# A change to a kernel

A Trainium2 kernel in raw Bass for eight cores. Each change is traced through the code before it is run; then its result is given, and at the end why.

## The inputs

From the reference program:

~~~python
kernel_name = 'mk_macaron_d1_jaxref_r4_82e7c3'
_drawn_inputs = setup_inputs
def setup_inputs(seed: int=0):
    np.random.seed(seed)
    _w = jnp.asarray
    def _L0_attn_setup():
        import jax, jax.numpy as jnp
        import numpy as np
        B, L, E, H = (1, 1024, 256, 16)
        D = E // H
        EPS = 1e-06
        key = jax.random.key(seed)
        k1, k2, k3 = jax.random.split(key, 3)
        x = jax.random.normal(k1, (B, L, E), dtype=jnp.float32)
        qkv_w = jax.random.normal(k2, (E, 3 * E), dtype=jnp.float32) / np.sqrt(E)
        qkv_b = jnp.zeros((3 * E,), dtype=jnp.float32)
        out_w = jax.random.normal(k3, (E, E), dtype=jnp.float32) / np.sqrt(E)
        out_b = jnp.zeros((E,), dtype=jnp.float32)
        return {'x': x, 'qkv_w': qkv_w, 'qkv_b': qkv_b, 'out_w': out_w, 'out_b': out_b}
    _L0_attn_in = _L0_attn_setup()
    def _L0_ffn_setup():
        import jax, jax.numpy as jnp
        import numpy as np
        DIM = 256
        HIDDEN = 768
        SCALE = 1.0 / 127.0
        def _dequant(w_int, dtype):
            return w_int.astype(dtype) * jnp.asarray(SCALE, dtype)
        key = jax.random.key(seed)
        k_x, k_g, k_u, k_d = jax.random.split(key, 4)
        x = jax.random.normal(k_x, (4, 512, DIM), dtype=jnp.float32)
        w_gate = jax.random.randint(k_g, (HIDDEN, DIM), -127, 128, dtype=jnp.int32)
        w_up = jax.random.randint(k_u, (HIDDEN, DIM), -127, 128, dtype=jnp.int32)
        w_down = jax.random.randint(k_d, (DIM, HIDDEN), -127, 128, dtype=jnp.int32)
        return {'x': x, 'w_gate': w_gate, 'w_up': w_up, 'w_down': w_down}
    _L0_ffn_in = _L0_ffn_setup()
    _d = {'L0_attn_x': _L0_attn_in['x'], 'L0_attn_qkv_w': _L0_attn_in['qkv_w'], 'L0_attn_qkv_b': _L0_attn_in['qkv_b'], 'L0_attn_out_w': _L0_attn_in['out_w'], 'L0_attn_out_b': _L0_attn_in['out_b'], 'L0_ffn_w_gate': _L0_ffn_in['w_gate'], 'L0_ffn_w_up': _L0_ffn_in['w_up'], 'L0_ffn_w_down': _L0_ffn_in['w_down']}
    _x0 = _d['L0_attn_x']
    _d['L0_attn_x'] = jax.random.normal(jax.random.fold_in(jax.random.key(seed), 1), (8, 1024, 256), dtype=_x0.dtype)
    del _x0
    return _d
def setup_inputs(seed=0):
    import zlib
    import numpy as np
    out = dict(_drawn_inputs(seed))
    spreads = {'L0_attn_qkv_b': (0.0, 2.0), 'L0_attn_out_b': (0.0, 2.0)}
    factors = {'L0_attn_qkv_w': 24.792, 'L0_attn_out_w': 8.0}
    for name, (base, spread) in spreads.items():
        noise = np.random.default_rng([zlib.crc32(name.encode()), seed]).standard_normal(out[name].shape)
        drawn = base * np.exp(spread * noise) if base else spread * noise
        out[name] = jnp.asarray(drawn.astype(out[name].dtype))
    for name, factor in factors.items():
        out[name] = (out[name] * factor).astype(out[name].dtype)
    return out
~~~

## The kernel

This version passes the check below. Parts that the changes do not touch are left out, as marked.

~~~python
from contextlib import ExitStack
import concourse.bass as bass
from concourse import mybir
FP32 = mybir.dt.float32
FP16 = mybir.dt.float16
I32 = mybir.dt.int32
ALU = mybir.AluOpType
ACT = mybir.ActivationFunctionType
AX = mybir.AxisListType
CORES = 8
P = 128
L, E, H = 1024, 256, 16
D = E // H
F = 768
HALF = L // 2
T = HALF // P
PAIR = 2 * P
SUB = P // 2
GROUP = 32
KE = E // P
KF = F // P
# ... lines 22 to 28 left out
LIMITS = ((128.0, 0.0), (128.0, 0.0), (128.0, 0.0), (16.0, 2.0 ** -6), (16.0, 2.0 ** -6), (4096.0, 0.0))
NL = len(LIMITS)
GATE, UP = 0, 1
# ... lines 32 to 43 stand in the diff
N_LN = 6
N_GU = 2 * NS
N_DN = 8
N_CH = 2 * T
N_SUB = 2 * N_CH
N_PROJ = 8
N_VP = 4
def build(nc, x, w_gate, w_up, w_down, w_qkv, b_cols, b_v, w_out, b_out, out):
    x_t = x.rearrange("(h t p) e -> h p t e", h=2, p=P)
    out_t = out.rearrange("(h t p) e -> h p t e", h=2, p=P)
    with ExitStack() as ctx:
        def sb(name, shape, dt=FP32):
            return ctx.enter_context(nc.sbuf_tensor(name, shape, dt))
        def sem(name):
            return ctx.enter_context(nc.semaphore(name))
        ps = ctx.enter_context(nc.psum_tensor("ps", [P, 8, 512], FP32))
# ... lines 60 to 66 left out
        bqk_up = sb("bqk_up", [P, 4])
        bv = sb("bv", [P, E])
        bo = sb("bo", [P, E])
        ident = sb("ident", [P, P])
# ... lines 71 to 82 left out
        ones = sb("ones", [P, HALF])
# ... lines 84 to 98 left out
        within = sb("within", [1, 2 * NL])
        use_split = sb("use_split", [1, 1], I32)
        spare_act = sb("spare_act", [P, 1])
# ... lines 102 to 108 stand in the diff
        mean2 = sb("mean2", [P, T])
        gap = sb("gap", [P, T])
# ... lines 111 to 115 left out
        silu = sb("silu", [P, 2, HALF])
        hT = sb("hT", [P, 2, KF, HALF])
        h32 = sb("h32", [P, 2, HALF])
# ... lines 119 to 131 stand in the diff
        no_state = sb("no_state", [P, GROUP])
        den = sb("den", [P, T, GROUP])
        den_tok = sb("den_tok", [P, T, GROUP])
        rden_tok = sb("rden_tok", [P, T, H])
# ... lines 136 to 141 stand in the diff
        oT16 = oT[:, :, :].bitcast(FP16).rearrange("p k (s n) -> p k s n", s=2)
        gate_up_loaded = [[sem(f"w_{name}_loaded_{i}") for i in range(2)] for name in ("gate", "up")]
# ... lines 144 to 150 left out
        consts_ready = sem("consts_ready")
# ... lines 152 to 168 left out
        xn_ready = sem("xn_ready")
# ... lines 170 to 174 left out
        silu_done = sem("silu_done")
        h_done = sem("h_done")
# ... lines 177 to 179 left out
        res_done = sem("res_done")
        xb_done = sem("xb_done")
        proj_done = sem("proj_done")
        relu_done = sem("relu_done")
        min_done = sem("min_done")
        elu_done = sem("elu_done")
        kq_done = sem("kq_done")
        vp_done = sem("vp_done")
        v_done = sem("v_done")
        kt_done = sem("kt_done")
        ktok_done = sem("ktok_done")
        qz_done = sem("qz_done")
        kcum_done = sem("kcum_done")
        z_done = sem("z_done")
        den_done = sem("den_done")
        den_copied = sem("den_copied")
        rden_ready = sem("rden_ready")
        s_done = sem("s_done")
        masked = sem("masked")
# ... lines 199 to 212 left out
        res2_done = sem("res2_done")
# ... lines 214 to 221 left out
        def v_pair(keys, t, f, g):
            return v_tok[keys, t, f * 8 + 2 * g:f * 8 + 2 * g + 2, 0:D]
        def v_padded(keys, t, h):
            flat = v_tok[keys, t].rearrange("p h d -> p (h d)")
            at = 2 * D * h - D * (h % 2)
            return flat[:, at:at + 2 * D]
# ... lines 228 to 263 left out
        def _(pool):
            nc.gpsimd.memset(zeros16[:, :], 0.0).then_inc(zeros_ready, 1)
            nc.gpsimd.memset(minus_half[:, :], -0.5)
# ... lines 267 to 289 stand in the diff
                        s = n % NS
                        pool.wait_ge(h_hi_done, b * N_GU + (n + 1))
                        nc.gpsimd.tensor_tensor(hT16[:, s // KF, s % KF, 1, :], h32[:, n % 2, :],
                                                hT16[:, s // KF, s % KF, 0, :], ALU.subtract).then_inc(h_lo_done, 1)
            def lo_of_o(split, b, n):
                if split:
                    tok = slice(n % T * P, n % T * P + P)
                    pool.wait_ge(o_hi_done, b * N_CH + (n + 1))
                    nc.gpsimd.tensor_tensor(oT16[:, :, 1, tok], o32[:, :, tok], oT16[:, :, 0, tok],
                                            ALU.subtract).then_inc(o_lo_done, 1)
            def program(split, b):
                ln = b * N_LN
                pow_rstd(ln + 1)
                lo_of_h(split, b, (0,))
# ... lines 304 to 326 stand in the diff
                lo_of_h(split, b, range(18, 2 * NS - 1))
            program(True, 0)
            again_unless_within(pool, program)
        @block.scalar
        def _(act):
            def float16_of(j, i):
# ... lines 333 to 335 left out
                nc.scalar.activation(w16[:, :, cols], w[:, :, cols].bitcast(I32), ACT.Copy).then_inc(ready, 1)
# ... lines 337 to 340 left out
            def copy_xt(split, h, at):
                for i in range(2):
                    tok = slice(i * PAIR, i * PAIR + PAIR)
                    dst = xT16[:, h, :, 0, tok] if split else xT[:, h, :, tok]
                    act.wait_ge(xt_done, 2 * (at - 1) + i + 1)
                    nc.scalar.activation(dst, ps[:, XT_BANK[(at - 1) % N_LN] + i, :].rearrange("p (k n) -> p k n", k=KE),
                                         ACT.Copy).then_inc(xt_copied, 1)
            def gate(split, b, steps):
                for n in steps:
                    s = n % NS
                    act.wait_ge(gate_done, b * N_GU + (n + 1))
                    act.wait_ge(h_done, b * N_GU + (n - 1 + 2))
                    nc.scalar.activation(silu[:, n % 2, :], ps[:, GATE, :], ACT.Silu,
                                         scale=W_SCALE / XN_UP).then_inc(silu_done, 1)
                    if split:
# ... lines 356 to 365 stand in the diff
                        nc.scalar.activation(elu_m[:, 0, :], src, ACT.Relu, bias=minus_bqk[:, j:j + 1],
                                             scale=-c_att).then_inc(relu_done, 1)
                    else:
                        act.wait_ge(min_done, b * 4 + (2 * h + j // 2 + 1))
                    nc.scalar.activation(elu_r[:, j % 2, :], src, ACT.Relu, bias=bqk[:, j:j + 1], scale=c_att)
                    if j % 2 == 0:
# ... lines 372 to 386 stand in the diff
                if h:
                    act.wait_ge(state_done, b * 2 + h)
                for a in range(2):
                    for v in range(2):
                        last = nc.scalar.activation(
# ... lines 392 to 394 left out
                last.then_inc(kv_done, 1)
            def copy_den(b, h):
                act.wait_ge(den_done, b * 2 + (h + 1))
                nc.scalar.activation(den[:, :, :], ps[:, DEN, 0:P].rearrange("p (c i) -> p c i", i=GROUP), ACT.Identity,
                                     bias=den_eps[:, 0:1]).then_inc(den_copied, 1)
            def repeat_rden(b, h):
                act.wait_ge(rtok_done, b * 2 + (h + 1))
                nc.scalar.activation(rden_rep[:, :, :],
                                     rden_tok[:, :, :].rearrange("p c h -> p (c h)").unsqueeze(2).broadcast_to([P, T * H, D]),
                                     ACT.Copy).then_inc(rrep_done, 1)
            def copy_rden(split, b, h):
# ... lines 406 to 412 stand in the diff
                    tok = slice(n % T * P, n % T * P + P)
                    act.wait_ge(o_done, b * N_CH + (n + 1))
                    nc.scalar.activation(oT16[:, :, 0, tok], o32[:, :, tok], ACT.Copy).then_inc(o_hi_done, 1)
            def load_table(func):
                nc.scalar.activation(spare_act[:, 0:1], zero[:, 0:1], func)
            def program(split, b):
# ... lines 419 to 422 left out
                gate(split, b, (0, 1, 2))
                if split:
                    hi_of_attention_weights()
                gate(split, b, (3,))
# ... lines 427 to 447 stand in the diff
                copy_den(b, 1)
                repeat_rden(b, 1)
# ... lines 450 to 468 left out
        def _(dve):
# ... lines 470 to 494 left out
            def ln_apply(src, at):
                dve.wait_ge(rstd_ready, at)
                if at > 1:
                    dve.wait_ge(xt_done, 2 * (at - 1))
                for t in range(T):
                    last = nc.vector.tensor_scalar(xn[:, t, :], src[:, t, :], mean[:, t:t + 1],
                                                   rstd[:, t:t + 1], ALU.subtract, ALU.mult)
                    if t % 2:
                        last.then_inc(xn_ready, 1)
# ... lines 504 to 520 left out
            def last_lo_of_h(split, b, n):
                if split:
                    s = n % NS
                    dve.wait_ge(h_hi_done, b * N_GU + (n + 1))
                    dve.wait_ge(h_lo_done, b * N_GU + (n + 2))
                    nc.vector.tensor_tensor(hT16[:, s // KF, s % KF, 1, :], h32[:, n % 2, :],
                                            hT16[:, s // KF, s % KF, 0, :], ALU.subtract).then_inc(h_lo_done, 1)
            def residual(split, b, ffn, h):
                for i in range(2):
                    src = (xr if ffn else xin)[:, h, 2 * i:2 * i + 2, :]
                    dve.wait_ge(dn_done, b * N_DN + (4 * ffn + 2 * h + i + 1))
                    nc.vector.scalar_tensor_tensor(out=xr[:, h, 2 * i:2 * i + 2, :],
                                                   in0=ps[:, DOWN + i, :].rearrange("p (t e) -> p t e", t=2),
                                                   scalar=0.5 * W_SCALE / (H_UP if split else 1.0), in1=src,
# ... lines 535 to 544 stand in the diff
                c_att = 1.0 / (XN_UP * (W_UP if split else 1.0))
# ... lines 546 to 552 stand in the diff
                last.then_inc(v_done, 1)
            def scan(b, h):
                for f in range(KE):
# ... lines 556 to 569 stand in the diff
                if h:
                    first = kv[:, :, :, :, 0:1].rearrange("p f v e m -> p (f v e) m")
# ... lines 572 to 574 left out
                nc.vector.tensor_tensor_scan(state[:, h].rearrange("p f x m -> p (f x m)"),
                                             resume[:, :, :].rearrange("p x m -> p (x m)"),
                                             kv[:, :, :, :, :].rearrange("p f v e m -> p (f v e m)"),
                                             0.0, ALU.mult, ALU.add).then_inc(state_done, 1)
# ... lines 579 to 584 left out
            def normalise(split, b, n):
                tok = slice(n % T * P, n % T * P + P)
                dve.wait_ge(rden_ready, b * 4 + (n // 2 + 1))
                dve.wait_ge(pv_done, b * N_CH + (n // T + 1) * T)
                nc.vector.tensor_tensor(
                    (o32 if split else oT)[:, :, tok].rearrange("p f (a q) -> p a f q", a=2),
                    ps[:, NUM:NUM + 2, n % T * P:n % T * P + P].rearrange("p a (f q) -> p a f q", f=KE),
                    rden[:, n % T].rearrange("p f (a q) -> p a f q", a=2), ALU.mult).then_inc(o_done, 1)
            def attention_residual(split, b, h):
                dve.wait_ge(xb_done, b * 2 + (h + 1))
                for i in range(2):
                    dve.wait_ge(op_done, b * N_VP + (2 * h + i + 1))
# ... lines 597 to 603 stand in the diff
                for q in range(4):
                    rows = slice(GROUP * q, GROUP * q + GROUP)
                    nc.vector.memset(quad[rows, :], float(GROUP * q))
                    nc.vector.memset(quad_sub[rows, :], float(GROUP * (q % 2)))
                dve.wait_ge(index_steps, 1)
                nc.vector.tensor_tensor_scan(iota[:, :], row_ones[:, :], row_ones[:, :], 0.0,
                                             ALU.mult, ALU.add).then_inc(index_steps, 1)
                dve.wait_ge(index_steps, 2)
                nc.vector.transpose(in_quad[:, :], iota[:, 0:GROUP]).then_inc(index_steps, 1)
# ... lines 613 to 631 left out
            def biases(split, b):
# ... lines 633 to 635 left out
                nc.vector.tensor_scalar(bqk_up[:, :], bqk[:, :], XN_UP * (W_UP if split else 1.0), None,
                                        ALU.mult).then_inc(bqk_up_ready, 1)
# ... lines 638 to 644 left out
            def compare_with_limits():
                dve.wait_ge(hits_counted, 1)
# ... lines 647 to 665 stand in the diff
            for i, (most, fewest) in enumerate(LIMITS):
                nc.vector.memset(upper[:, i:i + 1], most)
# ... lines 668 to 677 left out
            def program(split, b):
                ln = b * N_LN
                def step(*ns):
                    for n in ns:
                        gate_times_up(split, b, n)
# ... lines 683 to 709 left out
                residual(split, b, 0, 0)
                own(res_done, b * N_DN + 2 + 2)
                ln_stats(xr[:, 0], ln + 3)
                step(7)
# ... lines 714 to 757 stand in the diff
                own(res2_done, b * 4 + 4)
                ln_stats(xr[:, 1], ln + 6)
                step(16)
                ln_apply(xr[:, 1], ln + 6)
# ... lines 762 to 789 left out
        def _(pe):
            HI, LO = 0, 1
            pairs = ((HI, HI), (HI, LO), (LO, HI))
            def product(dst, terms):
                for i, (stationary, moving) in enumerate(terms):
                    last = nc.tensor.matmul(dst, stationary, moving, start=(i == 0), stop=(i == len(terms) - 1))
                return last
            def keep_clock(bank, count):
                for _ in range(count):
                    nc.tensor.matmul(ps[:, bank, :], zeros16[:, 0:P], zeros16[:, :], start=True, stop=True)
            def transpose_xn(at):
                for i in range(2):
                    pe.wait_ge(xn_ready, 2 * (at - 1) + i + 1)
                    for f in range(KE):
                        for t in (2 * i, 2 * i + 1):
                            col = f * PAIR + (t % 2) * P
                            last = nc.tensor.transpose(ps[:, XT_BANK[(at - 1) % N_LN] + i, col:col + P],
                                                       xn[:, t, f * P:f * P + P], ident[:, :])
                    last.then_inc(xt_done, 1)
            def wait_xt(split, at):
                pe.wait_ge(xt_copied, 2 * at)
                if split:
                    pe.wait_ge(xt_lo_done, 2 * at)
            def gate_up(split, b, n, parts=(0, 1)):
                h, m = divmod(n % NS, KF)
                cols = slice(m * P, m * P + P)
                for j in parts:
# ... lines 817 to 821 left out
                    else:
                        w = (wg, wu)[j]
                        terms = [(w[:, k, cols], xT[:, h, k, :]) for k in range(KE)]
# ... lines 825 to 831 left out
            def down(split, b, *steps):
                for n in steps:
# ... lines 834 to 838 left out
                    for i in range(2):
                        if k == 0:
                            pe.wait_ge(res_done, b * N_DN + (4 * ffn + 2 * h + i - 1 + 2))
                        for t in (2 * i, 2 * i + 1):
                            tok = slice(t * P, t * P + P)
                            dst = ps[:, DOWN + i, (t % 2) * E:(t % 2) * E + E]
                            parts = [hT16[:, h, k, r, tok] for r in (HI, LO)] if split else [hT[:, h, k, tok]]
                            for r, part in enumerate(parts):
                                last = nc.tensor.matmul(dst, part, (wd16 if split else wd)[:, k, :],
                                                        start=(k == 0 and r == 0 and t % 2 == 0), stop=(k == KF - 1),
# ... lines 849 to 869 stand in the diff
                        if split:
                            terms = [(xT16[:, h, k, s, tok], wqkv16[:, k, r, 2 * E:3 * E])
                                     for k in range(KE) for s, r in pairs]
                        else:
                            terms = [(xT[:, h, k, tok], wqkv[:, k, 2 * E:3 * E]) for k in range(KE)]
                        last = product(ps[:, V_BANK[h] + i, (t % 2) * E:(t % 2) * E + E], terms)
                    last.then_inc(vp_done, 1)
            def transpose_k(b, h):
                pe.wait_ge(kq_done, b * N_PROJ + (4 * h + 4 + 2))
                for i in range(2):
                    pe.wait_ge(v_done, b * N_VP + (2 * h + i + 1))
# ... lines 881 to 894 stand in the diff
                    for g in (2 * i, 2 * i + 1):
                        rows = slice(GROUP * g, GROUP * g + GROUP)
# ... lines 897 to 904 stand in the diff
                pe.wait_ge(ktok_done, b * N_VP + (2 * h + 2))
                if h:
                    pe.wait_ge(o_done, b * N_CH + T)
                for c in range(T):
                    for f in range(KE):
                        for g in range(4):
                            rows = slice(GROUP * g, GROUP * g + GROUP)
                            col = f * P + GROUP * g
                            at = (c * KE + f) * GROUP
# ... lines 914 to 920 stand in the diff
                pe.wait_ge(state_done, b * 2 + (h + 1))
                for c in range(T):
                    for f in range(KE):
                        for a in range(2):
                            at = c * P + a * SUB
                            m = 2 * c + a
                            for g in range(4):
                                rows = slice(GROUP * g, GROUP * g + GROUP)
                                if m:
                                    before = state[rows, h, f, :, m - 1]
# ... lines 931 to 937 stand in the diff
                c = n % T
                if c == 0:
                    pe.wait_ge(past_done, b * 2 + (n // T + 1))
                pe.wait_ge(masked, b * N_CH + (n + 1))
                for f in range(KE):
                    col = c * P + f * SUB
                    for v in range(2):
                        for g in range(4):
# ... lines 946 to 978 stand in the diff
                        pe.wait_ge(o_lo_done if split else o_done, b * N_CH + (T * h + t + 1))
                        if split:
                            terms = [(oT16[:, f, s, tok], wo16[:, f, r, :]) for f in range(KE) for s, r in pairs]
                        else:
                            terms = [(oT[:, f, tok], wo[:, f, :]) for f in range(KE)]
                        last = product(ps[:, OUT_BANK[h] + i, (t % 2) * E:(t % 2) * E + E], terms)
                    last.then_inc(op_done, 1)
            def program(split, b):
# ... lines 987 to 1006 left out
                gate_up(split, b, 7)
                gate_up(split, b, 8)
                down(split, b, 6)
# ... lines 1010 to 1078 stand in the diff
                down(split, b, 13)
                output(split, b, 1)
                gate_up(split, b, 15)
# ... lines 1082 to 1133 left out
~~~

## The check

Each version is built for the chip and then run in the instruction-level simulator with its race detector on. The run must end, and the outputs must be finite and agree with the reference within bounds. A version can fail by a data race, a semaphore race, a deadlock, NaN or inf, wrong values, a read of memory that it has not written, or a refusal by the build. The simulator fills memory that was never written with NaN and refuses most reads of bytes that still belong to an earlier tile. The race detector takes semaphore waits and drains, with what follows from them, as order. Queue order serves between TensorE's matmuls and transposes, except in the row-tile case below; on another engine it does not order a compute instruction's write after an earlier compute instruction's read, whatever the distance. It also counts as data races, when nothing orders them, two engines on one PSUM bank and 32-partition quadrant, reads included; two matmuls from different row tiles of one tiling mode into one bank and quadrant; and two Pool instructions in which different Q7 cores both read or both write the same 16 partitions, the cores being counted from each operand's start partition. A wait on an engine's compute instruction covers its earlier compute instructions. Most reads of SBUF or PSUM bytes last written under another tensor's name are refused, padding included.

## Change 1, to the kernel above

~~~diff
--- before.py
+++ after.py
@@ -32,12 +32,12 @@
 DOWN = 2
 SC = 4
 NUM = 6
-XT_BANK = (SC, SC, SC, DOWN, DOWN, SC)
-PROJ_BANK = (GATE, UP, SC, SC + 1)
-SC_BANK = (SC, SC, SC, SC, SC, DOWN, SC, SC)
-DEN = GATE
-V_BANK = (NUM, DOWN)
-OUT_BANK = (DOWN, SC)
+XT_BANK = (SC, SC, SC, DOWN, GATE, SC)
+PROJ_BANK = ((GATE, UP, SC, SC + 1), (GATE, UP, DOWN, DOWN + 1))
+DEN = DOWN
+V_BANK = (NUM, GATE)
+KT_BANK = (NUM, DOWN)
+OUT_BANK = (GATE, SC)
 WARM = (26, 3, 4, 4, 5, 4)
 NS = 2 * KF
 PARTS = (slice(0, 2 * P), slice(2 * P, F))
@@ -102,7 +102,6 @@
         spare = sb("spare", [P, 10])
         xin = sb("xin", [P, 2, T, E])
         xr = sb("xr", [P, 2, T, E])
-        xb = sb("xb", [P, 2, T, E])
         xn = sb("xn", [P, T, E])
         xT = sb("xT", [P, 2, KE, HALF])
         stats = sb("stats", [P, T, 6])
@@ -119,13 +118,10 @@
         elu_m = sb("elu_m", [P, 2, HALF])
         elu_e = sb("elu_e", [P, 2, HALF])
         elu_r = sb("elu_r", [P, 2, HALF])
-        kT = sb("kT", [P, KE, HALF])
-        qT = sb("qT", [P, KE, HALF])
-        qz = sb("qz", [P, KE, 2, HALF])
+        qz = sb("qz", [P, 2, KE, 2, HALF])
         kcum = sb("kcum", [P, 2, KE, HALF])
-        z = sb("z", [P, KE, HALF])
         k_tok = sb("k_tok", [P, T, E])
-        v_tok = sb("v_tok", [P, T, H, 2 * D])
+        v_tok = sb("v_tok", [P, 2 * T, H, 2 * D])
         scores = sb("scores", [P, 3, 2, 2, KE, 2, SUB])
         kv = sb("kv", [P, KE, 2, D, 2 * T])
         state = sb("state", [P, 2, KE, GROUP, 2 * T])
@@ -136,6 +132,9 @@
         rden = sb("rden", [P, T, KE, P])
         oT = sb("oT", [P, KE, HALF])
         o32 = sb("o32", [P, KE, HALF])
+        kT = hT[:, :, 0:KE]
+        qT = hT[:, :, KE:2 * KE]
+        z = hT[:, :, 2 * KE:3 * KE]
         rden_rep = elu_m[:, :, :].rearrange("p j n -> p (j n)").rearrange("p (x d) -> p x d", d=D)
         xT16 = xT[:, :, :, :].bitcast(FP16).rearrange("p h k (s n) -> p h k s n", s=2)
         hT16 = hT[:, :, :, :].bitcast(FP16).rearrange("p h k (s n) -> p h k s n", s=2)
@@ -267,23 +266,25 @@
             nc.gpsimd.memset(den_eps[:, :], DEN_EPS)
             nc.gpsimd.memset(zero[:, :], 0.0).then_inc(consts_ready, 1)
             nc.gpsimd.memset(ones[:, :], 1.0)
-            nc.gpsimd.memset(v_tok[:, :, :, :], 0.0).then_inc(consts_ready, 1)
+            nc.gpsimd.memset(v_tok[:, 0:T], 0.0)
+            nc.gpsimd.memset(v_tok[:, T:2 * T], 0.0).then_inc(consts_ready, 1)
             pool.wait_ge(consts_ready, 1)
             def pow_rstd(at):
                 pool.wait_ge(var_ready, at)
                 nc.gpsimd.tensor_tensor(rstd[:, :], var_eps[:, :], minus_half[:, :], ALU.pow).then_inc(rstd_ready, 1)
             def add_b_out(b, h):
-                pool.wait_ge(res_done, b * N_DN + (2 * h + 2 + 2))
-                nc.gpsimd.tensor_tensor(xb[:, h], xr[:, h], bo[:, :].unsqueeze(1).broadcast_to([P, T, E]),
+                pool.wait_ge(xn_ready, 2 * (b * N_LN + h + 3))
+                nc.gpsimd.tensor_tensor(xr[:, h], xr[:, h], bo[:, :].unsqueeze(1).broadcast_to([P, T, E]),
                                         ALU.add).then_inc(xb_done, 1)
-            def attention_in(b, h):
+            def second_heads(b, h):
                 for f in range(KE):
                     pool.wait_ge(kq_done, b * N_PROJ + (4 * h + f + 1 + 2))
-                    nc.gpsimd.tensor_tensor(qz[:, f, 1, :], qT[:, f, :],
+                    nc.gpsimd.tensor_tensor(qz[:, h, f, 1, :], qT[:, h, f, :],
                                             parity[:, 1:2].broadcast_to([P, HALF]), ALU.mult).then_inc(qz_done, 1)
+            def head_sums(b, h):
                 for f in range(KE):
                     pool.wait_ge(kcum_done, b * 4 + (2 * h + f + 1))
-                    nc.gpsimd.tensor_tensor(z[:, f, :], qT[:, f, :], kcum[:, h, f, :], ALU.mult).then_inc(z_done, 1)
+                    nc.gpsimd.tensor_tensor(z[:, h, f, :], qT[:, h, f, :], kcum[:, h, f, :], ALU.mult).then_inc(z_done, 1)
             def lo_of_h(split, b, steps):
                 if split:
                     for n in steps:
@@ -304,23 +305,20 @@
                 pow_rstd(ln + 2)
                 lo_of_h(split, b, range(1, 7))
                 pow_rstd(ln + 3)
-                lo_of_h(split, b, (7, 8, 9, 10))
-                attention_in(b, 0)
+                lo_of_h(split, b, range(7, 12))
+                second_heads(b, 0)
+                head_sums(b, 0)
+                pow_rstd(ln + 4)
                 add_b_out(b, 0)
-                lo_of_h(split, b, (11,))
-                pow_rstd(ln + 4)
-                lo_of_o(split, b, 0)
-                lo_of_o(split, b, 1)
-                lo_of_o(split, b, 2)
-                lo_of_o(split, b, 3)
-                attention_in(b, 1)
+                for n in range(T):
+                    lo_of_o(split, b, n)
+                second_heads(b, 1)
                 pow_rstd(ln + 5)
+                head_sums(b, 1)
                 add_b_out(b, 1)
                 lo_of_h(split, b, (12, 13))
-                lo_of_o(split, b, 4)
-                lo_of_o(split, b, 5)
-                lo_of_o(split, b, 6)
-                lo_of_o(split, b, 7)
+                for n in range(T, 2 * T):
+                    lo_of_o(split, b, n)
                 lo_of_h(split, b, (14, 15))
                 pow_rstd(ln + 6)
                 lo_of_h(split, b, (16,))
@@ -356,10 +354,10 @@
                         act.wait_ge(h_done, b * N_GU + (n + 1 + 2))
                         nc.scalar.activation(hT16[:, s // KF, s % KF, 0, :], h32[:, n % 2, :],
                                              ACT.Copy).then_inc(h_hi_done, 1)
-            def elu_parts(split, b, h):
+            def elu_parts(split, b, h, js=range(4)):
                 c_att = 1.0 / (XN_UP * (W_UP if split else 1.0))
-                for j in range(4):
-                    src = ps[:, PROJ_BANK[j], :]
+                for j in js:
+                    src = ps[:, PROJ_BANK[h][j], :]
                     act.wait_ge(proj_done, b * N_PROJ + (4 * h + j + 1))
                     act.wait_ge(kq_done, b * N_PROJ + (4 * h + j - 1 + 2))
                     if j % 2 == 0:
@@ -372,15 +370,17 @@
                         act.wait_ge(relu_done, b * 4 + (2 * h + j // 2 + 1))
                     nc.scalar.activation(elu_e[:, j % 2, :], elu_m[:, j % 2, :], ACT.Exp,
                                          scale=c_att if j % 2 else -1.0).then_inc(elu_done, 1)
-                for f in range(KE):
+                for f in js:
+                    if f >= KE:
+                        continue
                     act.wait_ge(kq_done, b * N_PROJ + (4 * h + f + 1 + 2))
-                    nc.scalar.activation(qz[:, f, 0, :], qT[:, f, :], ACT.Copy,
+                    nc.scalar.activation(qz[:, h, f, 0, :], qT[:, h, f, :], ACT.Copy,
                                          scale=parity[:, 0:1]).then_inc(qz_done, 1)
             def copy_k(b, h):
                 for i in range(2):
                     act.wait_ge(kt_done, b * N_VP + (2 * h + i + 1))
                     nc.scalar.activation(k_tok[:, 2 * i:2 * i + 2, :],
-                                         ps[:, V_BANK[h] + i, :].rearrange("p (t e) -> p t e", t=2),
+                                         ps[:, KT_BANK[h] + i, :].rearrange("p (t e) -> p t e", t=2),
                                          ACT.Copy).then_inc(ktok_done, 1)
             def copy_kv(b, h):
                 act.wait_ge(ku_done, b * 2 + (h + 1))
@@ -406,7 +406,7 @@
                 for i in range(2):
                     act.wait_ge(spread_done, b * 4 + (2 * h + i + 1))
                     nc.scalar.activation(rden[:, 2 * i:2 * i + 2],
-                                         ps[:, GATE + i, :].rearrange("p (c f q) -> p c f q", c=2, f=KE),
+                                         ps[:, DEN + i, :].rearrange("p (c f q) -> p c f q", c=2, f=KE),
                                          ACT.Copy, scale=O_UP if split else 1.0).then_inc(rden_ready, 1)
             def hi_of_o(split, b, n):
                 if split:
@@ -427,21 +427,19 @@
                 copy_xt(split, 1, ln + 2)
                 gate(split, b, range(4, 9))
                 copy_xt(split, 0, ln + 3)
-                gate(split, b, (9, 10))
+                gate(split, b, (9, 10, 11))
                 load_table(ACT.Exp)
                 elu_parts(split, b, 0)
-                load_table(ACT.Silu)
-                gate(split, b, (11,))
                 copy_k(b, 0)
                 copy_kv(b, 0)
-                load_table(ACT.Exp)
                 copy_den(b, 0)
+                repeat_rden(b, 0)
                 copy_xt(split, 1, ln + 4)
-                repeat_rden(b, 0)
                 copy_rden(split, b, 0)
+                elu_parts(split, b, 1, (0, 1))
                 for n in range(T):
                     hi_of_o(split, b, n)
-                elu_parts(split, b, 1)
+                elu_parts(split, b, 1, (2, 3))
                 load_table(ACT.Silu)
                 copy_k(b, 1)
                 copy_kv(b, 1)
@@ -535,10 +533,10 @@
                                                    op0=ALU.mult, op1=ALU.add).then_inc(res_done, 1)
             def min_of(b, h, j):
                 dve.wait_ge(proj_done, b * N_PROJ + (4 * h + j + 1))
-                nc.vector.tensor_scalar(elu_m[:, 1, :], ps[:, PROJ_BANK[j], :], bqk_up[:, j:j + 1], 0.0,
+                nc.vector.tensor_scalar(elu_m[:, 1, :], ps[:, PROJ_BANK[h][j], :], bqk_up[:, j:j + 1], 0.0,
                                         ALU.add, ALU.min).then_inc(min_done, 1)
             def q_or_k(b, h, j):
-                dst = (qT, kT)[j // 2][:, j % 2, :]
+                dst = (qT, kT)[j // 2][:, h, j % 2, :]
                 dve.wait_ge(elu_done, b * N_PROJ + (4 * h + j + 1))
                 nc.vector.tensor_tensor(dst, elu_e[:, j % 2, :], elu_r[:, j % 2, :], ALU.add).then_inc(kq_done, 1)
             def v_bank(split, b, h, i):
@@ -546,7 +544,7 @@
                 dve.wait_ge(vp_done, b * N_VP + (2 * h + i + 1))
                 for t in (2 * i, 2 * i + 1):
                     last = nc.vector.scalar_tensor_tensor(
-                        out=v_tok[:, t, :, 0:D],
+                        out=v_tok[:, T * h + t, :, 0:D],
                         in0=ps[:, V_BANK[h] + i, (t % 2) * E:(t % 2) * E + E].rearrange("p (h d) -> p h d", d=D),
                         scalar=c_att, in1=bv[:, :].rearrange("p (h d) -> p h d", d=D),
                         op0=ALU.mult, op1=ALU.add)
@@ -556,14 +554,14 @@
                     dve.wait_ge(kq_done, b * N_PROJ + (4 * h + 2 + f + 1 + 2))
                     if h:
                         dve.wait_ge(kcum_done, b * 4 + (f + 1))
-                    nc.vector.tensor_tensor_scan(kcum[:, h, f, :], ones[:, :], kT[:, f, :],
+                    nc.vector.tensor_tensor_scan(kcum[:, h, f, :], ones[:, :], kT[:, h, f, :],
                                                  kcum[:, 0, f, HALF - 1:HALF] if h else 0.0,
                                                  ALU.mult, ALU.add).then_inc(kcum_done, 1)
             def mask(b, n):
                 dve.wait_ge(s_done, b * 2 * N_CH + (2 * n + 2))
                 nc.vector.tensor_tensor(
                     scores[:, n % 3].rearrange("p w g f v q -> p (w g f v) q"),
-                    ps[:, SC_BANK[n]:SC_BANK[n] + 2, :].rearrange("p w (x q) -> p (w x) q", q=SUB),
+                    ps[:, SC:SC + 2, :].rearrange("p w (x q) -> p (w x) q", q=SUB),
                     causal_sub[:, :].unsqueeze(1).broadcast_to([P, H, SUB]), ALU.mult).then_inc(masked, 1)
             def states(b, h):
                 dve.wait_ge(kv_done, b * 2 + (h + 1))
@@ -597,7 +595,7 @@
                     nc.vector.scalar_tensor_tensor(out=xr[:, h, 2 * i:2 * i + 2, :],
                                                    in0=ps[:, OUT_BANK[h] + i, :].rearrange("p (t e) -> p t e", t=2),
                                                    scalar=1.0 / (O_UP * W_UP) if split else 1.0,
-                                                   in1=xb[:, h, 2 * i:2 * i + 2, :],
+                                                   in1=xr[:, h, 2 * i:2 * i + 2, :],
                                                    op0=ALU.mult, op1=ALU.add).then_inc(res2_done, 1)
             def identity():
                 nc.vector.memset(row_ones[:, :], 1.0).then_inc(index_steps, 1)
@@ -647,19 +645,19 @@
                 nc.vector.tensor_tensor(within[:, :], ps[0:1, NUM, 0:2 * NL], needed[:, :], ALU.is_ge).then_inc(check_steps, 1)
                 dve.wait_ge(check_steps, 2)
                 nc.vector.tensor_reduce(use_split[:, :], within[:, :], AX.X, ALU.min).then_inc(branch_ready, 1)
-            def projections_out(split, b, h):
+            def queries_out(b, h):
                 q_or_k(b, h, 0)
-                dve.wait_ge(consts_ready, 2)
                 dve.wait_ge(bqk_up_ready, b + 1)
                 min_of(b, h, 1)
                 q_or_k(b, h, 1)
+            def keys_out(b, h):
                 min_of(b, h, 3)
                 q_or_k(b, h, 2)
                 q_or_k(b, h, 3)
-            def values_and_scan(split, b, h):
+            def values_out(split, b, h):
+                dve.wait_ge(consts_ready, 2)
                 v_bank(split, b, h, 0)
                 v_bank(split, b, h, 1)
-                scan(b, h)
             def own(sem_, count):
                 dve.wait_ge(sem_, count)
             nc.vector.memset(no_state[:, :], 0.0)
@@ -714,44 +712,43 @@
                 ln_apply(xr[:, 0], ln + 3)
                 step(8)
                 lo_of_xt(split, 0, ln + 3)
-                step(9, 10)
-                projections_out(split, b, 0)
-                values_and_scan(split, b, 0)
-                step(11)
+                step(9, 10, 11)
+                queries_out(b, 0)
+                keys_out(b, 0)
+                values_out(split, b, 0)
+                scan(b, 0)
+                residual(split, b, 0, 1)
+                own(res_done, b * N_DN + 4 + 2)
                 mask(b, 0)
-                residual(split, b, 0, 1)
+                ln_stats(xr[:, 1], ln + 4)
                 states(b, 0)
-                own(res_done, b * N_DN + 4 + 2)
-                ln_stats(xr[:, 1], ln + 4)
                 mask(b, 1)
                 ln_apply(xr[:, 1], ln + 4)
                 reciprocals(b, 0)
                 mask(b, 2)
                 lo_of_xt(split, 1, ln + 4)
                 mask(b, 3)
-                normalise(split, b, 0)
-                normalise(split, b, 1)
-                normalise(split, b, 2)
-                normalise(split, b, 3)
-                projections_out(split, b, 1)
+                queries_out(b, 1)
+                for n in range(T):
+                    normalise(split, b, n)
+                keys_out(b, 1)
+                values_out(split, b, 1)
+                scan(b, 1)
                 attention_residual(split, b, 0)
                 own(res2_done, b * 4 + 2)
+                mask(b, 4)
                 ln_stats(xr[:, 0], ln + 5)
-                values_and_scan(split, b, 1)
-                mask(b, 4)
-                ln_apply(xr[:, 0], ln + 5)
                 states(b, 1)
                 mask(b, 5)
+                ln_apply(xr[:, 0], ln + 5)
                 reciprocals(b, 1)
+                mask(b, 6)
                 lo_of_xt(split, 0, ln + 5)
-                mask(b, 6)
+                mask(b, 7)
                 step(12)
-                mask(b, 7)
                 step(13)
-                normalise(split, b, 4)
-                normalise(split, b, 5)
-                normalise(split, b, 6)
-                normalise(split, b, 7)
+                for n in range(T, 2 * T):
+                    normalise(split, b, n)
                 step(14)
                 attention_residual(split, b, 1)
                 step(15)
@@ -849,21 +846,24 @@
                                                         skip_group_check=True)
                         if k == KF - 1:
                             last.then_inc(dn_done, 1)
-            def project_qk(split, b, h):
-                last_step = KF + 4 if h == 0 else NS - 1
-                for j in range(4):
+            def project_qk(split, b, h, js=range(4)):
+                for j in js:
                     col = j * P
                     if split:
                         terms = [(wqkv16[:, k, s, col:col + P], xT16[:, h, k, r, :])
                                  for k in range(KE) for s, r in pairs]
                     else:
                         terms = [(wqkv[:, k, col:col + P], xT[:, h, k, :]) for k in range(KE)]
-                    if j == 0:
-                        pe.wait_ge(silu_done, b * N_GU + last_step + 1)
-                    if j == 1:
-                        pe.wait_ge(h_done, b * N_GU + last_step + 1 + 2)
-                    product(ps[:, PROJ_BANK[j], :], terms).then_inc(proj_done, 1)
+                    if h == 0 and j == 0:
+                        pe.wait_ge(silu_done, b * N_GU + NS)
+                    if h == 0 and j == 1:
+                        pe.wait_ge(h_done, b * N_GU + NS + 2)
+                    if h == 1 and j == 2:
+                        pe.wait_ge(rden_ready, b * 4 + 2)
+                    product(ps[:, PROJ_BANK[h][j], :], terms).then_inc(proj_done, 1)
             def project_v(split, b, h):
+                if h:
+                    pe.wait_ge(kq_done, b * N_PROJ + (4 * h + 2 + 2))
                 for i in range(2):
                     for t in (2 * i, 2 * i + 1):
                         tok = slice(t * P, t * P + P)
@@ -881,14 +881,15 @@
                     for t in (2 * i, 2 * i + 1):
                         for f in range(KE):
                             col = (t % 2) * E + f * P
-                            last = nc.tensor.transpose(ps[:, V_BANK[h] + i, col:col + P],
-                                                       kT[:, f, t * P:t * P + P], ident[:, :])
+                            last = nc.tensor.transpose(ps[:, KT_BANK[h] + i, col:col + P],
+                                                       kT[:, h, f, t * P:t * P + P], ident[:, :])
                     last.then_inc(kt_done, 1)
             def score(b, n, i):
                 if i == 0 and n % T == 0:
+                    pe.wait_ge(kq_done, b * N_PROJ + (4 * (n // T) + 4 + 2))
                     pe.wait_ge(qz_done, b * 8 + (4 * (n // T) + 4))
                 if i == 0 and n > 0:
-                    pe.wait_ge(masked, b * N_CH + (0, 1, 2, 3, 4, 4, 5, 7)[n])
+                    pe.wait_ge(masked, b * N_CH + n)
                 if i == 1:
                     pe.wait_ge(s_done, b * 2 * N_CH + (2 * n + 1))
                 for f in range(KE):
@@ -897,8 +898,8 @@
                         col = i * KE * P + f * P
                         for a in range(2):
                             at = n % T * P + a * SUB
-                            last = nc.tensor.matmul(ps[a * SUB:a * SUB + SUB, SC_BANK[n] + g % 2, col:col + P],
-                                                    kT[rows, f, at:at + SUB], qz[rows, f, :, at:at + SUB],
+                            last = nc.tensor.matmul(ps[a * SUB:a * SUB + SUB, SC + g % 2, col:col + P],
+                                                    kT[rows, n // T, f, at:at + SUB], qz[rows, n // T, f, :, at:at + SUB],
                                                     start=True, stop=True)
                 last.then_inc(s_done, 1)
             def key_values(b, h):
@@ -914,7 +915,7 @@
                             for a in range(2):
                                 keys = slice(a * SUB, a * SUB + SUB)
                                 last = nc.tensor.matmul(ps[rows, NUM + a, at:at + GROUP],
-                                                        k_tok[keys, c, col:col + GROUP], v_pair(keys, c, f, g),
+                                                        k_tok[keys, c, col:col + GROUP], v_pair(keys, T * h + c, f, g),
                                                         start=True, stop=True)
                 last.then_inc(ku_done, 1)
             def past(b, h):
@@ -931,7 +932,7 @@
                                 else:
                                     before = state[rows, 0, f, :, 2 * T - 1] if h else no_state[rows, :]
                                 last = nc.tensor.matmul(ps[rows, NUM + a, c * P + f * SUB:c * P + f * SUB + SUB],
-                                                        before, qT[rows, f, at:at + SUB],
+                                                        before, qT[rows, h, f, at:at + SUB],
                                                         start=(c == 0 and f == 0), stop=False, skip_group_check=True)
                 last.then_inc(past_done, 1)
             def values(b, n):
@@ -946,33 +947,35 @@
                             for a in range(2):
                                 keys = slice(a * SUB, a * SUB + SUB)
                                 last = nc.tensor.matmul(ps[GROUP * g:GROUP * g + GROUP, NUM + a, col:col + SUB],
-                                                        v_padded(keys, c, 8 * f + 2 * g + v),
+                                                        v_padded(keys, n, 8 * f + 2 * g + v),
                                                         scores[keys, n % 3, g % 2, g // 2, f, v, :],
                                                         start=False, stop=True, skip_group_check=True)
                 last.then_inc(pv_done, 1)
-            def denominators(b, h, n):
+            def denominators(b, h):
                 pe.wait_ge(z_done, b * 4 + (2 * h + 2))
-                pe.wait_ge(silu_done, b * N_GU + n + 1)
+                if h == 0:
+                    pe.wait_ge(res_done, b * N_DN + 4 + 2)
+                else:
+                    pe.wait_ge(ktok_done, b * N_VP + 4)
                 for f in range(KE):
                     for j in range(4):
                         rows = slice(GROUP * j, GROUP * j + GROUP)
                         last = nc.tensor.matmul(ps[rows, DEN, 0:P], head_sel[:, f, :],
-                                                z[:, f, :].rearrange("p (c j i) -> p j c i", j=4, i=GROUP)[:, j],
+                                                z[:, h, f, :].rearrange("p (c j i) -> p j c i", j=4, i=GROUP)[:, j],
                                                 start=(f == 0), stop=(f == KE - 1), skip_group_check=True)
                 last.then_inc(den_done, 1)
-            def spread(b, h, n):
+            def spread(b, h):
                 pe.wait_ge(rrep_done, b * 2 + (h + 1))
-                pe.wait_ge(h_done, b * N_GU + n + 1 + 2)
                 for c in range(T):
                     for f in range(KE):
                         last = nc.tensor.transpose(
-                            ps[:, GATE + c // 2, (c % 2) * E + f * P:(c % 2) * E + f * P + P],
+                            ps[:, DEN + c // 2, (c % 2) * E + f * P:(c % 2) * E + f * P + P],
                             rden_rep[:, c * H + 8 * f:c * H + 8 * f + 8, :].rearrange("p h d -> p (h d)"), ident[:, :])
                     if c % 2:
                         last.then_inc(spread_done, 1)
             def output(split, b, h):
                 if h == 0:
-                    pe.wait_ge(res_done, b * N_DN + 4 + 2)
+                    pe.wait_ge(v_done, b * N_VP + 4)
                 for i in range(2):
                     for t in (2 * i, 2 * i + 1):
                         tok = slice(t * P, t * P + P)
@@ -1010,69 +1013,61 @@
                 transpose_xn(ln + 3)
                 gate_up(split, b, 9)
                 gate_up(split, b, 10)
+                gate_up(split, b, 11)
                 wait_xt(split, ln + 3)
                 if split:
                     pe.wait_ge(split_ready, 2)
                 project_qk(split, b, 0)
                 project_v(split, b, 0)
-                down(split, b, 7)
-                pe.wait_ge(elu_done, b * N_PROJ + 2)
-                gate_up(split, b, 11)
+                down(split, b, 7, 8, 9, 10, 11)
+                score(b, 0, 0)
                 transpose_k(b, 0)
-                score(b, 0, 0)
-                down(split, b, 8)
                 score(b, 0, 1)
-                down(split, b, 9, 10)
                 key_values(b, 0)
-                down(split, b, 11)
                 score(b, 1, 0)
-                denominators(b, 0, 11)
+                denominators(b, 0)
                 score(b, 1, 1)
                 past(b, 0)
                 values(b, 0)
                 score(b, 2, 0)
                 values(b, 1)
                 score(b, 2, 1)
+                pe.wait_ge(den_copied, b * 2 + 1)
                 transpose_xn(ln + 4)
+                score(b, 3, 0)
                 values(b, 2)
-                score(b, 3, 0)
-                spread(b, 0, 11)
                 score(b, 3, 1)
+                wait_xt(split, ln + 4)
+                spread(b, 0)
+                project_qk(split, b, 1, (0, 1))
                 values(b, 3)
-                pe.wait_ge(rden_ready, b * 4 + 2)
-                wait_xt(split, ln + 4)
-                pe.wait_ge(masked, b * N_CH + T)
-                project_qk(split, b, 1)
+                project_qk(split, b, 1, (2, 3))
+                project_v(split, b, 1)
                 output(split, b, 0)
-                pe.wait_ge(res2_done, b * 4 + 2)
-                project_v(split, b, 1)
-                keep_clock(NUM, WARM[4])
+                score(b, 4, 0)
                 transpose_k(b, 1)
-                score(b, 4, 0)
-                keep_clock(UP, WARM[5])
                 score(b, 4, 1)
                 key_values(b, 1)
                 score(b, 5, 0)
-                denominators(b, 1, 11)
+                denominators(b, 1)
                 score(b, 5, 1)
+                transpose_xn(ln + 5)
                 past(b, 1)
-                pe.wait_ge(masked, b * N_CH + 6)
-                transpose_xn(ln + 5)
                 values(b, 4)
                 score(b, 6, 0)
+                spread(b, 1)
                 values(b, 5)
                 score(b, 6, 1)
-                spread(b, 1, 11)
-                values(b, 6)
-                score(b, 7, 0)
-                pe.wait_ge(rden_ready, b * 4 + 4)
                 wait_xt(split, ln + 5)
                 gate_up(split, b, 12, (0,))
+                score(b, 7, 0)
+                values(b, 6)
+                gate_up(split, b, 12, (1,))
                 score(b, 7, 1)
-                gate_up(split, b, 12, (1,))
                 gate_up(split, b, 13, (0,))
                 values(b, 7)
                 gate_up(split, b, 13, (1,))
+                pe.wait_ge(rden_ready, b * 4 + 4)
                 down(split, b, 12)
                 gate_up(split, b, 14, (0,))
                 gate_up(split, b, 14, (1,))
~~~

### Trace

1. Hunks in order.
 - Banks: XT_BANK for ln+4 stays DOWN and for ln+5 becomes GATE. PROJ_BANK is per half. SC_BANK is gone, with scores always in 4 and 5. DEN becomes DOWN, V_BANK (NUM, GATE), KT_BANK (NUM, DOWN), OUT_BANK (GATE, SC).
 - Buffers: `xb` goes. kT, qT and z become views of hT. `qz` gains a half index and `v_tok` has 8 slots.
 - Pool: split memset; `add_b_out` in place on xr after `xn_ready`; `attention_in` split in two; new order.
 - Act: `elu_parts` takes js; `copy_k` and `copy_rden` banks; new order.
 - DVE: indices, xr for xb, projections and values split, new order.
 - PE: waits in project_qk/v, score, denominators, spread and output; new order; keep_clock calls dropped.

2. Space. xb frees 8 KiB, and kT, qT, z free 4 KiB each, 20 KiB in all. qz adds 8 KiB and v_tok 8 KiB. The net is 4 KiB less, so no overflow arises.

3. Does the aliasing destroy live h data? Half 0: qT is hT[:,0,2:4], kT hT[:,0,0:2], z hT[:,0,4:6]. Steps 0..5 of down read these; `down(split, b, 6)` stands before project_qk(0). The first write is `q_or_k`, after elu_done, after proj_done. The Trainium skill says matmuls complete in program order, so proj_done covers those reads. Half 1: down 7..11 read hT[:,1]; PE issues them before project_qk(1), whose proj_done gates every write of qT/kT[:,1]. z[:,1] follows kcum_done of half 1, later still.

4. Other direction: step 12 overwrites kT[:,0,0]. Its readers are transpose_k(0), scores 0..3 and scan(0). gate_up(12) is issued after all those PE reads and after denominators(0), whose z_done follows kcum_done. qT[:,0] (step 14) is read by past(0), Act, and Pool before z_done. kT[:,1] (step 18) is read by scores 4..7, issued before gate_up(14). All names resolve to the tensor hT, so no other tensor's bytes are read.

5. In-place bias. `pool.wait_ge(xn_ready, 2 * (b * N_LN + h + 3))`: b=0, h=0 gives 6, the second increment of ln_apply(ln+3), the last reader of xr[:,0]. h=1 gives 8, for ln+4. ln_stats is earlier on DVE and is covered. attention_residual waits xb_done before reading and writing xr, and that also orders its write after DVE's own reads.

6. Half 0 banks on PE. project_qk(0) takes GATE after silu_done 12 and UP after h_done 14, which is step 11 with offset 2; 4 and 5 are free by wait_xt(ln+3). project_v(0) takes 6 and 7. DOWN stays an open accumulation until down 11, with no other writer. score(0,0) waits kq_done 6, so elu j=2, 3 have left 4 and 5. qz_done 4 is two from Act and two from Pool; can half-1 increments meet it early? They need proj_done of half 1, which is behind this wait on PE. transpose_k(0) waits v_done 1 and 2 per bank.

7. denominators(0) writes bank 2: `pe.wait_ge(res_done, b * N_DN + 4 + 2)` means all four residual reads are done. Then den_copied 1 precedes transpose_xn(ln+4) into 2 and 3. wait_xt(ln+4) precedes spread(0) into 2 and 3, including the lo reads when split. rden_ready 2 precedes project_qk j=2 into bank 2.

8. elu_m is also rden_rep. repeat_rden(0) waits rtok_done, from DVE after its elu_done waits, so the Exp reads are over. elu_parts(1,(0,1)) comes after copy_rden(0), which waited both spread_done. min_of(1,1) on DVE follows `q_or_k(b, h, 0)`, whose elu_done 5 is after that. Counts: j=0 of half 1 waits kq_done 5 (elu_e[0] read by the third addition); after its four additions half 0 stands at 6. js=(0,1) emits both qz copies and (2,3) none, so qz_done reaches 8.

9. Half 1 banks. project_v(1) into 0 and 1 waits kq_done 4+2+2=8, both queries out, hence relu and min reads of 0 and 1 done. output(0) waits v_done 4. score(4,0) waits kq_done 10, and transpose_k(1) into 2 and 3 waits the same, so j=2, 3 are consumed. denominators(1) waits ktok_done 4, spread(1) rrep_done 2, behind copy_den(1). transpose_xn(ln+5) into 0 and 1 waits xn_ready, which DVE raises after attention_residual(0) read them. key_values(1) waits o_done 4 for banks 6 and 7. down(12) waits rden_ready 4.

10. Row tiles. score(n,0) waits masked n, so rows g=0,1 never meet rows g=2,3 of the step before; i=1 waits s_done 2n+1. The index n replaces the table: n=5 gives 5, mask(4). scores[n%3]: mask(7) writes slot 1, last read by values(4), issued before score(7,1), which mask(7) waits for. mask(3) writes slot 0 after values(0); mask(6) slot 0 after values(3).

11. v_tok. v_bank writes slot 4h+t; values(n) reads slot n, key_values T*h+c. The padding of slots 0..7 comes from the two memsets. `consts_ready` 2 sits on the second one and covers the first and `ones`. values_out waits it before v_bank and before scan; queries_out and keys_out touch neither.

12. Deadlock walk, first part. Pool lo_of_h 7..11 precedes second_heads(0); DVE steps 9..11 need PE gate_up 11, issued before the projections. down 7..11 needs these only. DVE scan(0), residual(0,1), mask(0): mask(0) needs score(0,1), behind transpose_k(0), behind v_done, given earlier. score(1,0) needs mask(0). states(0) needs key_values(0), issued earlier. reciprocals(0) needs copy_den(0) and so denominators(0), whose z_done needs scan(0) alone. repeat_rden(0) precedes copy_xt(ln+4) on Act; it needs DVE through reciprocals(0), which needs neither that copy nor the transpose.

13. Second part. queries_out(1) comes before normalise on DVE; Act elu (0,1) needs copy_rden(0), hence spread(0), hence wait_xt(ln+4), whose lo part comes before mask(3). values(3) needs mask(3), before queries_out(1). hi_of_o 0..3 need normalise, which needs values(3) on PE, blocked by nothing later. Keys follow. output(0) needs Pool lo_of_o 0..3, ahead of second_heads(1). Pool pow_rstd(ln+5) waits ln_stats after mask(4), needing score(4,1), before denominators(1); head_sums(1) comes next. spread(1) needs reciprocals(1), placed before mask(6). wait_xt(ln+5) needs lo_of_xt after mask(6), and score(6,1) is earlier. gate_up 13 part 1 needs step 12, after mask(7), after score(7,1). No cycle appears. The Act tail after repeat_rden(1) is left out; copy_xt and copy_rden in either order find their PE producers issued before wait_xt.

14. WAR on o32 and rden. normalise(4) and hi_of_o(4) follow attention_residual(0)'s op_done. copy_rden(1) follows spread_done, behind reciprocals(1), after normalise(3). Closed.

15. Weighing. No fault is found. The riskiest access is the pair of queries and keys stored inside hT while the down projection is open; proj_done behind down 0..6, and behind down 11 for half 1, closes it. The remaining risk lies in left-out lines: a leftover use of `xb`, or the order of the Act tail. The forecast is that the version passes.

Verdict before the run: it passes the check (chance of passing: 85 in 100).

### Result

The version passed the check.

## Why change 1 passed

A near version failed with a data race:

~~~text
RaceCondition: Single-core race (core 0)
READ(hT) without proper synchronization with prior op WRITE(hT) which is DVE instruction #122, but this READ is only synchronized with DVE instructions through #121.
Prior Instruction I-921 : DVE TensorTensor wait:S[elu_done]>=3 out=[dt.float32@hT_set:[[6144, 128], [1, 512]]] in=[dt.float32@elu_e_set:[[1024, 128], [1, 512]], dt.float32@elu_r_set:[[1024, 128], [1, 512]]] op=AluOpType.add  update:S[kq_done]++1
[cut]
~~~

From that version to this one:

~~~diff
--- before.py
+++ after.py
@@ -887,7 +887,8 @@
             def score(b, n, i):
                 if i == 0 and n % T == 0:
+                    pe.wait_ge(kq_done, b * N_PROJ + (4 * (n // T) + 4 + 2))
                     pe.wait_ge(qz_done, b * 8 + (4 * (n // T) + 4))
                 if i == 0 and n > 0:
-                    pe.wait_ge(masked, b * N_CH + (0, 1, 2, 3, 4, 4, 5, 7)[n])
+                    pe.wait_ge(masked, b * N_CH + n)
                 if i == 1:
                     pe.wait_ge(s_done, b * 2 * N_CH + (2 * n + 1))
~~~

The easiest break was the first score reading keys before DVE had written them. `score(b, 0, 0)` now runs before `transpose_k(b, 0)` and reads `kT`, a view of `hT`. The line `pe.wait_ge(kq_done, b * N_PROJ + (4 * (n // T) + 4 + 2))` waits for 6, the last key addition of half 0.

The near version lacked it. Its remaining wait, `qz_done` 4, rests on the two query additions and, through Act's j=3 wait on `min_done`, on `min_of(b, 0, 3)`. #122 waits `elu_done` 3, so it is `q_or_k(b, 0, 2)`, writing the first keys, and `min_of(b, 0, 3)` stands directly before it in `keys_out`, which fits the message's #121. The printed part of the message names `hT` but no reader. The added wait stands only in `score`, and `transpose_k` and `scan` have their own `kq_done` waits for these keys, so the reader is the score matmul. By the checker's rule, semaphore waits and what follows from them make the order, and none covered #122.

In the kernel before the change, `transpose_k(b, 0)`, with its own wait on 6, stood before `score(b, 0, 0)` and protected this read.

The same hunk replaces the `masked` table. Its n=5 entry was 4, which would let `score(b, 5, 0)` write banks 4 and 5 while `mask(b, 4)` reads them; the new index asks for 5. Its n=6 entry was 5, which does not reach `mask(b, 5)`, but the `xn_ready` waits of `transpose_xn(ln + 5)`, issued before `score(b, 6, 0)`, cover that read, since `ln_apply` stands after `mask(b, 5)` on DVE. The near version still had this table, but the message shown reports only the read of `hT`, so no run shown confirms this second race.

On a chip. No chip run of this version is shown, and a pass in the simulator leaves that open.

The trace in hindsight. Step 6 decided it: it has score(0,0) wait for `kq_done` 6, but uses that only for banks 4 and 5 and does not say that the wait also orders the key data in `hT`. Step 10 closes the `masked` index, with n=5 giving 5. Step 15 names `proj_done` as the closing line, which covers the overwriting of h data rather than the read of new keys. The pass settles, for the simulator only, the doubts of step 15 about left-out uses of `xb` and the Act tail; steps 4 and 13 also leaned on unprinted parts of `gate_up` and the step helper.

To carry over. When a change moves a consumer ahead of another instruction on its queue, check whether that instruction's wait was what ordered the consumer's operand data, and follow each remaining semaphore back to the exact write it covers.
